# A change to a kernel

A Trainium2 kernel in raw Bass. Each change is traced through the code before it is run; then its result is given, and at the end why.

## The inputs

From the reference program:

~~~python
kernel_name = 'mk_conv_preact_d1_conv_nchw256_r2_d849b3'
_drawn_inputs = setup_inputs
def setup_inputs(seed: int=0):
    np.random.seed(seed)
    _w = jnp.asarray
    def _rec_inputs():
        import jax
        import jax.numpy as jnp
        _gk = jax.random.key(seed)
        x = -0.0002091 + 1 * jax.random.normal(jax.random.fold_in(_gk, 1), (32, 128, 56, 56), jnp.float32)
        return x
    x = _rec_inputs()
    def _L0_conv_setup():
        import jax, jax.numpy as jnp
        import numpy as np
        THRESHOLD = 0.05
        def _quantize(weight, Wp, Wn):
            max_val = jnp.max(jnp.abs(weight))
            safe_max = jnp.where(max_val > 0, max_val, jnp.ones_like(max_val))
            w_norm = jnp.where(max_val > 0, weight / safe_max, weight)
            delta = THRESHOLD * jnp.max(jnp.abs(w_norm))
            tern = jnp.where(w_norm > delta, 1.0, jnp.where(w_norm < -delta, -1.0, 0.0)).astype(weight.dtype)
            wq = jnp.where(tern > 0, Wp[0] * tern, jnp.where(tern < 0, Wn[0] * tern, tern))
            return wq
        key = jax.random.key(seed)
        k1, k2, k3 = jax.random.split(key, 3)
        x = jax.random.normal(k1, (32, 128, 56, 56), dtype=jnp.float32)
        weight = jax.random.normal(k2, (128, 128, 3, 3), dtype=jnp.float32) * 0.05
        bias = jax.random.normal(k3, (128,), dtype=jnp.float32) * 0.01
        Wp = jnp.ones((1,), dtype=jnp.float32)
        Wn = jnp.ones((1,), dtype=jnp.float32)
        return {'x': x, 'weight': weight, 'bias': bias, 'Wp': Wp, 'Wn': Wn}
    _L0_conv_all = _L0_conv_setup()
    _L0_conv_in = {k: v for k, v in _L0_conv_all.items() if k in ('weight', 'bias', 'Wp', 'Wn')}
    del _L0_conv_all
    return {'x': x, 'L0_conv_weight': _L0_conv_in['weight'], 'L0_conv_bias': _L0_conv_in['bias'], 'L0_conv_Wp': _L0_conv_in['Wp'], 'L0_conv_Wn': _L0_conv_in['Wn']}
def setup_inputs(seed=0):
    import zlib
    import numpy as np
    out = dict(_drawn_inputs(seed))
    spreads = {}
    factors = {'L0_conv_bias': 174.019}
    for name, (base, spread) in spreads.items():
        noise = np.random.default_rng([zlib.crc32(name.encode()), seed]).standard_normal(out[name].shape)
        drawn = base * np.exp(spread * noise) if base else spread * noise
        out[name] = jnp.asarray(drawn.astype(out[name].dtype))
    for name, factor in factors.items():
        out[name] = (out[name] * factor).astype(out[name].dtype)
    return out
~~~

## The kernel

This version passes the check below. Parts that the changes do not touch are left out, as marked.

~~~python
from contextlib import ExitStack
import concourse.bass as bass
from concourse import mybir
P = 128
GROUPS = 32
EPS = 1e-5
THRESHOLD = 0.05
NORM_SCALE = 256.0
VAR_SCALE = (NORM_SCALE / 2) ** -2
X_BUFS = 4
HALVES = 2
C, D, A, B = range(4)
EVEN, ODD = range(2)
BANKS = 4
VAR_COL, MEAN_COL = 510, 511
HI, LO = range(2)
PSUM_BANK = 512
WARM_UP = 6
TURNS = (0.5, -0.5, -1.0)
ALU = mybir.AluOpType
ACT = mybir.ActivationFunctionType
F16 = mybir.dt.float16
F32 = mybir.dt.float32
I32 = mybir.dt.int32
AX_X = mybir.AxisListType.X
def conv_preact_kernel(nc, x, weight, bias, wp, wn, out):
    N_IMG, CH, H, W = x.shape
    TAPS = 3
    PAIRS = W // 2
    ROWS = H // HALVES
    COLS = ROWS * PAIRS
    BANK_ROWS = H // BANKS
    BANK_COLS = BANK_ROWS * PAIRS
    FIRST_ROWS = ROWS + 1
    GROUP_N = CH // GROUPS * H * W
# ... lines 36 to 40 left out
    with ExitStack() as ctx:
        def sb(name, shape, dt=F32):
            return ctx.enter_context(nc.sbuf_tensor(name, shape, dt))
        def sem(name):
            return ctx.enter_context(nc.semaphore(name))
        x_sb = [sb(f"x{b}", [P, H, W]) for b in range(X_BUFS)]
        plane = [sb(f"plane{j}", [P, H, PAIRS]) for j in range(4)]
        other_c = sb("other_c", [P, H, PAIRS])
        parts = sb("parts", [P, 2, 4, 2, H, PAIRS], F16)
        c_sb = sb("c_sb", [P, BANKS, BANK_ROWS, PAIRS])
# ... lines 51 to 59 left out
        group_mean = sb("group_mean", [P, P])
# ... lines 61 to 70 left out
        eps_sb = sb("eps_sb", [P, 1])
        neg_eps_sb = sb("neg_eps_sb", [P, 1])
        root_of_zero = sb("root_of_zero", [P, 1])
        out_scale = sb("out_scale", [P, 2, 2])
        sums = sb("sums", [P, X_BUFS, 2])
        first_sum = sb("first_sum", [P, 1])
        negmean = sb("negmean", [P, X_BUFS])
        neg2mean = sb("neg2mean", [P, X_BUFS])
        neg_var = sb("neg_var", [P, X_BUFS])
        std = sb("std", [P, X_BUFS])
        rstd0 = sb("rstd0", [P, X_BUFS])
        newton = sb("newton", [P, X_BUFS])
        norm_scale = sb("norm_scale", [P, X_BUFS])
        even_ps = ctx.enter_context(nc.psum_tensor("even_rows", [P, BANKS * PSUM_BANK], F32))
        odd_ps = ctx.enter_context(nc.psum_tensor("odd_rows", [P, BANKS * PSUM_BANK], F32))
        STATS_BANK = (BANKS - 1) * PSUM_BANK
        var_ps = odd_ps[:, STATS_BANK + VAR_COL:STATS_BANK + VAR_COL + 1]
        stats_ps = odd_ps[:, STATS_BANK + VAR_COL:STATS_BANK + MEAN_COL + 1]
        mean_ps = odd_ps[:, STATS_BANK + MEAN_COL:STATS_BANK + MEAN_COL + 1]
        def product_ps(odd, b0=0, b1=BANKS):
            banks = (odd_ps if odd else even_ps)[:].rearrange("p (b c) -> p b c", c=PSUM_BANK)
            return banks[:, b0:b1, 0:BANK_COLS].rearrange("p b (r w) -> p b r w", w=PAIRS)
# ... lines 93 to 113 left out
        sum_ready = sem("sum_ready")
        mean_summed = sem("mean_summed")
        negmean_ready = sem("negmean_ready")
        sumsq_ready = sem("sumsq_ready")
        var_summed = sem("var_summed")
        var_ready = sem("var_ready")
        std_ready = sem("std_ready")
        rstd_ready = sem("rstd_ready")
        newton_ready = sem("newton_ready")
        scale_of_x_ready = sem("scale_of_x_ready")
        edges_ready = sem("edges_ready")
        plane_ready = [sem(f"plane_ready{j}") for j in range(4)]
        hi_ready = [sem(f"hi_ready{j}") for j in range(4)]
        lo_ready = [sem(f"lo_ready{j}") for j in range(4)]
        product_done = [sem(f"product_done{j}") for j in range(4)]
        c_ready = sem("c_ready")
        d_ready = sem("d_ready")
        even_done = sem("even_done")
# ... lines 132 to 138 left out
        def wait(eng, s, value):
            if not (isinstance(value, int) and value <= 0):
                eng.wait_ge(s, value)
# ... lines 142 to 147 left out
            def count(self, per=1, plus=0):
                return self.q * (per * X_BUFS) + (self.j * per + plus)
            def half(self, h, per=1, plus=0):
                return self.count(HALVES * per, h * per + plus)
        def slots(p, eng, emit, ahead=3):
# ... lines 153 to 166 left out
        def plane_of(img, j):
            return other_c if j == C and img.pair else plane[j]
        def sum_of(img):
            k = (img.buf - 1) % X_BUFS
            return sums[:, k, 1:2]
        def b_slice(img):
            return slice(img.buf, img.buf + 1)
        def part(img, j, which):
            return parts[:, img.pair, j, which]
        def first_rows(t, h):
            return t[:, h * FIRST_ROWS:FIRST_ROWS + h * (H - FIRST_ROWS), :]
# ... lines 178 to 255 left out
        def _(pool):
# ... lines 257 to 272 left out
            def run(p):
                def difference_b(img, h):
                    rows = slice(h * ROWS, (h + 1) * ROWS)
                    even = columns(x_sb[img.buf], EVEN)
                    ins = nc.gpsimd.tensor_tensor(plane[B][:, rows, 0:PAIRS - 1], even[:, rows, 0:PAIRS - 1],
                                                  even[:, rows, 1:], ALU.subtract)
                    if h:
                        ins.then_inc(plane_ready[B], 1)
                def first_half_b(img, now):
                    pool.wait_ge(x_loaded[img.buf], img.turn * 32 + 32)
                    wait(pool, lo_ready[B], img.count())
                    if now:
                        wait(pool, product_done[A], now.half(1, 1, 1))
                        if now.j:
                            pool.wait_ge(lo_ready[C], img.count(plus=1))
                    else:
                        pool.wait_ge(var_ready, img.count(plus=1))
                    difference_b(img, 0)
                def second_half_b(img, prev):
                    if prev:
                        wait(pool, product_done[B], prev.half(1, 1, 1))
                        pool.wait_ge(lo_ready[D], img.count(plus=1))
                    else:
                        pool.wait_ge(plane_ready[A], img.count(plus=1))
                    difference_b(img, 1)
                def add_residual(img, h):
                    written = img.count(plus=1)
                    if not isinstance(written, int):
                        written = pool.to_reg(written)
                    pool.wait_ge(consts_ready, 2 + len(TURNS))
                    pool.wait_ge(even_done, written)
                    pool.wait_ge(odd_done, written)
                    y = y_sb[img.buf][:, ROWS * h:ROWS * (h + 1), :].rearrange("p h w -> p (h w)")
                    of = (out_dram if p else x_dram)[img.count(plus=-p * N_IMG)][:, h * 2 * COLS:(h + 1) * 2 * COLS]
                    pool.dma_start(y, of, accum_op=ALU.add).then_inc(residual_added[img.buf][h], 16)
                def emit(prev, now, nxt, far):
                    if now:
                        second_half_b(now, prev)
                    if prev and now:
                        add_residual(prev, 0)
                        if nxt or p:
                            add_residual(prev, 1)
                    if nxt:
                        first_half_b(nxt, now)
                slots(p, pool, emit)
            run(0)
            pool.wait_ge(flag_ready, 1)
            with pool.If(pool.value_load(differ[0:1, 0:1], min_val=0, max_val=1) != 0):
                run(1)
        @block.scalar
        def _(act):
# ... lines 324 to 329 left out
            def run(p):
                def copy_c(img):
                    if p == 0:
                        act.wait_ge(scale_ready, 1)
                        act.wait_ge(bias_loaded, 16)
                    act.wait_ge(product_done[C], img.half(HALVES - 1, 1, 1))
                    wait(act, odd_done, img.count())
                    nc.scalar.activation(c_sb[:], product_ps(EVEN), ACT.Identity, bias=(no_bias if p else bias_sb)[:, 0:1],
                                         scale=out_scale[:, p, 0:1]).then_inc(c_ready, 1)
                def copy_d(img):
                    act.wait_ge(product_done[D], img.half(HALVES - 1, 1, 1))
                    wait(act, even_done, img.count())
                    nc.scalar.activation(d_sb[:], product_ps(ODD), ACT.Identity, bias=(no_bias if p else bias_sb)[:, 0:1],
                                         scale=out_scale[:, p, 1:2]).then_inc(d_ready, 1)
                def make_hi(img, j):
                    act.wait_ge(scale_of_x_ready, img.count(plus=1))
                    act.wait_ge(plane_ready[j], img.count(plus=1))
                    if j in (A, B):
                        act.wait_ge(edges_ready, img.count(plus=1))
                    wait(act, product_done[j], img.count(HALVES, -HALVES))
                    nc.scalar.activation(part(img, j, HI), plane_of(img, j)[:], ACT.Copy,
                                         scale=norm_scale[:, b_slice(img)]).then_inc(hi_ready[j], 1)
                def centre(img):
                    act.wait_ge(sum_ready, img.count(plus=1))
                    act.wait_ge(negmean_ready, img.count(plus=1))
                    c = plane_of(img, C)
                    nc.scalar.activation(c[:], c[:], ACT.Identity,
                                         bias=neg2mean[:, b_slice(img)]).then_inc(plane_ready[C], 1)
                def make_first_hi(img):
                    act.wait_ge(scale_of_x_ready, img.count(plus=1))
                    act.wait_ge(plane_ready[C], img.count(plus=1))
                    wait(act, product_done[C], img.count(HALVES, -HALVES))
                    for h, ready in ((0, half_hi_ready), (1, hi_ready[C])):
                        nc.scalar.activation(first_rows(part(img, C, HI), h), first_rows(plane_of(img, C), h), ACT.Copy,
                                             scale=norm_scale[:, b_slice(img)]).then_inc(ready, 1)
                def take_mean(img):
                    if img.j in (0, 2, 3):
                        act.wait_ge(mean_summed, 3 * p + max(img.j, 1))
                    else:
                        act.wait_ge(var_summed, img.count())
                    b = b_slice(img)
                    nc.scalar.activation(neg2mean[:, b], mean_ps, ACT.Copy, scale=2.0)
                    nc.scalar.activation(negmean[:, b], mean_ps, ACT.Copy).then_inc(negmean_ready, 1)
                def edges(img):
                    act.wait_ge(negmean_ready, img.count(plus=1))
                    for j in (A, B):
                        wait(act, lo_ready[j], img.count())
                    xs, bias = x_sb[img.buf], negmean[:, b_slice(img)]
                    nc.scalar.activation(plane[A][:, :, 0], xs[:, :, 1], ACT.Identity, bias=bias)
                    nc.scalar.activation(plane[B][:, :, PAIRS - 1], xs[:, :, W - 2], ACT.Identity,
                                         bias=bias).then_inc(edges_ready, 1)
                def sum_squares(img):
                    act.wait_ge(negmean_ready, img.count(plus=1))
                    nc.scalar.activation(junk[:], x_sb[img.buf][:].rearrange("p h w -> p (h w)"), ACT.Square,
                                         bias=negmean[:, b_slice(img)],
                                         accum_out=sums[:, img.buf, 0:1]).then_inc(sumsq_ready, 1)
                def root(img):
                    act.wait_ge(var_summed, img.count(plus=1))
                    variance(img)
                    nc.scalar.activation(std[:, b_slice(img)], var_ps, ACT.Sqrt, bias=eps_sb[:],
                                         scale=-VAR_SCALE).then_inc(std_ready, 1)
                def variance(img):
                    nc.scalar.activation(neg_var[:, b_slice(img)], var_ps, ACT.Identity, bias=neg_eps_sb[:],
                                         scale=VAR_SCALE).then_inc(var_ready, 1)
                def emit(prev, now, nxt, far):
                    first_slot, second_slot = not now and not prev, now and not prev
                    third_slot = prev and prev.j == 0
                    if first_slot:
                        take_mean(nxt)
                        sum_squares(nxt)
# ... lines 400 to 413 left out
                        make_hi(nxt, C)
                        make_hi(nxt, D)
                        edges(nxt)
                    elif third_slot:
                        take_mean(nxt)
                        sum_squares(nxt)
                        copy_c(now)
                        make_hi(now, A)
                        root(nxt)
                        make_hi(now, B)
                        copy_d(now)
                        centre(nxt)
                        make_hi(nxt, C)
                        take_mean(far)
                        centre(far)
                        make_hi(nxt, D)
                        edges(nxt)
                        make_hi(nxt, A)
                        sum_squares(far)
                    elif now:
                        make_hi(now, B)
                        if nxt and prev.j != 1:
                            centre(nxt)
                        if nxt:
                            root(nxt)
                        if far:
                            take_mean(far)
                        copy_c(now)
                        copy_d(now)
                        if nxt:
                            make_hi(nxt, C)
                            make_hi(nxt, D)
                            edges(nxt)
                            make_hi(nxt, A)
                        if far:
                            sum_squares(far)
                slots(p, act, emit)
            run(0)
            act.wait_ge(flag_ready, 1)
            with act.If(act.value_load(differ[0:1, 0:1], min_val=0, max_val=1) != 0):
                for h in range(HALVES):
                    act.wait_ge(y_stored[1][h], N_IMG // X_BUFS * 16)
                act.dma_start(w_raw, weight.rearrange("o i h w -> o (i h w)")).then_inc(w_loaded, 16)
                run(1)
        @block.vector
        def _(dve):
# ... lines 460 to 493 left out
            def run(p):
# ... lines 495 to 502 left out
                def make_c(img):
                    dve.wait_ge(x_loaded[img.buf], img.turn * 32 + 32)
                    wait(dve, lo_ready[C], img.count(plus=-1))
                    xs = x_sb[img.buf]
                    nc.vector.scalar_tensor_tensor(plane_of(img, C)[:], columns(xs, EVEN), 1.0, columns(xs, ODD), ALU.mult, ALU.add,
                                                   accum_out=sum_of(img)).then_inc(sum_ready, 1)
# ... lines 509 to 529 left out
                def make_d(img):
                    plane_free(img, D)
                    xs = x_sb[img.buf]
                    nc.vector.tensor_tensor(plane[D][:], columns(xs, ODD), columns(xs, EVEN),
                                            ALU.subtract).then_inc(plane_ready[D], 1)
                def make_a(img):
                    plane_free(img, A)
                    odd = columns(x_sb[img.buf], ODD)
                    nc.vector.tensor_tensor(plane[A][:, :, 1:], odd[:, :, 1:], odd[:, :, 0:PAIRS - 1],
                                            ALU.subtract).then_inc(plane_ready[A], 1)
                def first_rstd(img):
                    b = b_slice(img)
                    dve.wait_ge(std_ready, img.count(plus=1))
                    nc.vector.reciprocal(rstd0[:, b], std[:, b]).then_inc(rstd_ready, 1)
                def newton_factor(img):
                    b = b_slice(img)
                    dve.wait_ge(rstd_ready, img.count(plus=1))
                    nc.vector.tensor_scalar(newton[:, b], rstd0[:, b], rstd0[:, b], neg_var[:, b],
                                            ALU.mult, ALU.mult).then_inc(newton_ready, 1)
                def scale_of_x(img):
                    b = b_slice(img)
                    dve.wait_ge(newton_ready, img.count(plus=1))
                    nc.vector.tensor_scalar(norm_scale[:, b], newton[:, b], 3.0, rstd0[:, b],
                                            ALU.add, ALU.mult).then_inc(scale_of_x_ready, 1)
                def rstd_of_x(img):
                    first_rstd(img)
                    newton_factor(img)
                    scale_of_x(img)
                def make_lo(img, j):
                    dve.wait_ge(hi_ready[j], img.count(plus=1))
                    nc.vector.scalar_tensor_tensor(part(img, j, LO), plane_of(img, j)[:], norm_scale[:, b_slice(img)],
                                                   part(img, j, HI), ALU.mult, ALU.subtract).then_inc(lo_ready[j], 1)
                def make_first_lo(img):
                    for h, hi, lo in ((0, half_hi_ready, half_lo_ready), (1, hi_ready[C], lo_ready[C])):
                        dve.wait_ge(hi, p + 1 if h == 0 else img.count(plus=1))
                        nc.vector.scalar_tensor_tensor(first_rows(part(img, C, LO), h), first_rows(plane_of(img, C), h),
                                                       norm_scale[:, b_slice(img)], first_rows(part(img, C, HI), h),
                                                       ALU.mult, ALU.subtract).then_inc(lo, 1)
                def output_rows(img, odd):
                    prod, other, ready, done = ((A, d_sb, d_ready, even_done), (B, c_sb, c_ready, odd_done))[odd]
                    dve.wait_ge(product_done[prod], img.half(HALVES - 1, 1, 1))
                    dve.wait_ge(ready, img.count(plus=1))
                    for h in range(HALVES):
                        wait(dve, y_stored[img.buf][h], img.turn * 16)
                    nc.vector.scalar_tensor_tensor(columns_of(y_sb[img.buf], 0, BANKS, odd), product_ps(odd),
                                                   out_scale[:, p, 0:1], other[:], ALU.mult, ALU.add).then_inc(done, 1)
# ... lines 576 to 588 left out
                def last_output_rows(img, b0, b1, odd, done):
                    prod, other = ((A, d_sb), (B, c_sb))[odd]
                    if b1 % 2:
                        dve.wait_ge(last_bank_done[odd], p + 1)
                    else:
                        dve.wait_ge(product_done[prod], img.half(b1 // 2 - 1, 1, 1))
                    dve.wait_ge(last_residual, 4 * p + 2 * (b0 // 2) + odd + 1)
                    wait(dve, y_stored[img.buf][b0 // 2], img.turn * 16)
                    nc.vector.scalar_tensor_tensor(columns_of(y_sb[img.buf], b0, b1, odd), product_ps(odd, b0, b1), out_scale[:, p, 0:1], other[:, b0:b1],
                                                   ALU.mult, ALU.add).then_inc(done, 1)
                def emit(prev, now, nxt, far):
                    first_slot, second_slot = not now and not prev, now and not prev
                    third_slot = prev and prev.j == 0
                    if first_slot:
                        if p == 0:
                            local_max()
# ... lines 605 to 625 left out
                        make_lo(nxt, C)
                        make_c(far)
                        make_lo(nxt, D)
                    elif now and nxt:
                        output_rows(prev, ODD)
                        if third_slot:
                            make_a(now)
                        if far:
                            make_c(far)
                        make_lo(now, A)
                        first_rstd(nxt)
                        make_d(nxt)
                        newton_factor(nxt)
                        make_lo(now, B)
                        scale_of_x(nxt)
                        make_a(nxt)
                        make_lo(nxt, C)
                        output_rows(now, EVEN)
                        make_lo(nxt, D)
                    elif now:
                        output_rows(prev, ODD)
                        make_lo(now, A)
                        make_lo(now, B)
                        if p == 0:
                            add_half_residual(prev)
                        for odd in (EVEN, ODD):
# ... lines 652 to 657 left out
                        last_output_rows(now, 2, 3, ODD, last_rows_done[ODD])
                        last_output_rows(now, 3, 4, EVEN, even_done)
                        last_output_rows(now, 3, 4, ODD, odd_done)
                slots(p, dve, emit)
            run(0)
            with dve.If(dve.value_load(differ[0:1, 0:1], min_val=0, max_val=1) != 0):
                negative_weights()
                run(1)
        @block.tensor
        def _(pe):
            def run(p):
# ... lines 669 to 671 left out
                def turn_weights(of):
                    pe.wait_ge(w_ternary, p + 1)
                    taps = {C: ((0, 0), (1, 0), (2, 0)), D: ((0, 1), (1, 0), (2, 1)), A: ((0, 2),), B: ((2, 2),)}
                    for j in of:
# ... lines 676 to 680 left out
                        ins.then_inc(w_turned, 1)
                def warm_up():
                    for _ in range(WARM_UP):
                        nc.tensor.matmul(odd_ps[:, 0:TAPS * P], turn[:, 0],
                                         turn[:].rearrange("p k c -> p (k c)"), start=True, stop=True)
                def sum_first_mean(img):
                    pe.wait_ge(sum_ready, img.count(plus=1))
                    nc.tensor.matmul(mean_ps, group_mean[:], first_sum[:], start=True, stop=False)
                    nc.tensor.matmul(mean_ps, group_mean[:], sum_of(img), start=False,
                                     stop=True).then_inc(mean_summed, 1)
                def sum_mean(img, start):
                    pe.wait_ge(sum_ready, img.count(plus=1))
                    nc.tensor.matmul(mean_ps, group_mean[:], sum_of(img), start=start, stop=True,
                                     skip_group_check=not start).then_inc(mean_summed, 1)
                def sum_stats(img, ahead):
                    pe.wait_ge(sumsq_ready, img.count(plus=1))
                    if ahead:
                        pe.wait_ge(sum_ready, ahead.count(plus=1))
                        nc.tensor.matmul(stats_ps, group_mean[:], sums[:, img.buf, :], start=True,
                                         stop=True).then_inc(var_summed, 1)
                    else:
                        nc.tensor.matmul(var_ps, group_mean[:], sums[:, img.buf, 0:1], start=True,
                                         stop=True).then_inc(var_summed, 1)
                def sum_var(img, start):
                    pe.wait_ge(sumsq_ready, img.count(plus=1))
                    nc.tensor.matmul(var_ps, group_mean[:], sums[:, img.buf, 0:1], start=start, stop=True,
                                     skip_group_check=not start).then_inc(var_summed, 1)
                def multiply(img, prod, b, done=None):
                    odd = prod in (D, B)
                    for kh, which in ((1, HI), (0, HI), (0, LO), (2, HI), (2, LO), (1, LO)):
# ... lines 711 to 719 left out
                        ins.then_inc(done, 1)
                def emit(prev, now, nxt, far):
                    first_slot, second_slot = not now and not prev, now and not prev
                    third_slot = prev and prev.j == 0
                    if first_slot:
                        wait(pe, odd_done, nxt.count())
                        wait(pe, even_done, nxt.count())
                        if p == 0:
                            turn_max()
                        sum_first_mean(nxt)
                        pe.wait_ge(negmean_ready, nxt.count(plus=1))
                        turn_weights((C, D))
                        sum_stats(nxt, far)
                        pe.wait_ge(std_ready, nxt.count(plus=1))
                        pe.wait_ge(negmean_ready, far.count(plus=1))
                        turn_weights((A, B))
                        warm_up()
                    if second_slot:
                        pe.wait_ge(w_ready, 4 * p + 2)
                    if now:
                        if second_slot:
                            pe.wait_ge(half_lo_ready, p + 1)
                        else:
                            pe.wait_ge(lo_ready[C], now.count(plus=1))
                        wait(pe, even_done, now.count())
                        multiply(now, C, 0)
                        multiply(now, C, 1)
                        if second_slot:
                            pe.wait_ge(lo_ready[C], now.count(plus=1))
                        multiply(now, C, 2)
                        multiply(now, C, 3)
                        wait(pe, odd_done, now.count())
                        if third_slot:
                            sum_mean(nxt, start=True)
                        pe.wait_ge(lo_ready[D], now.count(plus=1))
                        multiply(now, D, 0)
                        if nxt and not second_slot and not third_slot:
                            sum_stats(nxt, far)
                        multiply(now, D, 1)
                        if second_slot:
                            pe.wait_ge(w_ready, 4 * p + 4)
                        multiply(now, D, 2)
                        if second_slot:
                            sum_var(nxt, start=True)
                        if third_slot:
                            pe.wait_ge(negmean_ready, nxt.count(plus=1))
                            sum_var(nxt, start=False)
                        if nxt:
                            pe.wait_ge(std_ready, nxt.count(plus=1))
                        if far and not second_slot and not third_slot:
                            pe.wait_ge(negmean_ready, far.count(plus=1))
                        multiply(now, D, 3)
                        pe.wait_ge(lo_ready[A], now.count(plus=1))
                        pe.wait_ge(c_ready, now.count(plus=1))
                        multiply(now, A, 0)
                        multiply(now, A, 1)
                        if nxt:
                            multiply(now, A, 2)
                            multiply(now, A, 3)
                        pe.wait_ge(lo_ready[B], now.count(plus=1))
                        pe.wait_ge(d_ready, now.count(plus=1))
                        if third_slot:
                            sum_mean(far, start=False)
                        multiply(now, B, 0)
                        multiply(now, B, 1)
                        if not nxt:
                            multiply(now, A, 2, done=last_bank_done[EVEN])
                        multiply(now, B, 2, done=None if nxt else last_bank_done[ODD])
                        if not nxt:
                            multiply(now, A, 3)
                        if third_slot:
                            pe.wait_ge(negmean_ready, far.count(plus=1))
                        multiply(now, B, 3)
                slots(p, pe, emit)
            pe.wait_ge(consts_ready, 2 + len(TURNS))
# ... lines 795 to 798 left out
_INS = ['x', 'L0_conv_weight', 'L0_conv_bias', 'L0_conv_Wp', 'L0_conv_Wn']
def kernel(**inputs):
# ... lines 801 to 806 left out
    for name in _INS:
        a = _np.ascontiguousarray(inputs[name])
        arrays[f"in_{name}_dram"] = a
        args.append(nc.dram_tensor(f"in_{name}_dram", a.shape, _mybir.dt.from_np(a.dtype), kind="ExternalInput").ap())
    shape = inputs['x'].shape
    args.append(nc.dram_tensor("out_0_dram", shape, _mybir.dt.float32, kind="ExternalOutput").ap())
# ... lines 813 to 816 left out
~~~

## The check

Each version is built for the chip and then run in the instruction-level simulator with its race detector on. The run must end, and the outputs must be finite and agree with the reference within bounds. A version can fail by a data race, a semaphore race, a deadlock, NaN or inf, wrong values, a read of memory that it has not written, or a refusal by the build. The simulator fills memory that was never written with NaN and refuses most reads of bytes that still belong to an earlier tile.

## Change 1, to the kernel above

~~~diff
--- before.py
+++ after.py
@@ -44,7 +44,9 @@
         def sem(name):
             return ctx.enter_context(nc.semaphore(name))
         x_sb = [sb(f"x{b}", [P, H, W]) for b in range(X_BUFS)]
-        plane = [sb(f"plane{j}", [P, H, PAIRS]) for j in range(4)]
+        plane_c, plane_d = sb("plane_c", [P, H, PAIRS]), sb("plane_d", [P, H, PAIRS])
+        planes_ab = sb("planes_ab", [P, 2, H, PAIRS])
+        plane = [plane_c, plane_d, planes_ab[:, 0], planes_ab[:, 1]]
         other_c = sb("other_c", [P, H, PAIRS])
         parts = sb("parts", [P, 2, 4, 2, H, PAIRS], F16)
         c_sb = sb("c_sb", [P, BANKS, BANK_ROWS, PAIRS])
@@ -84,9 +86,14 @@
         even_ps = ctx.enter_context(nc.psum_tensor("even_rows", [P, BANKS * PSUM_BANK], F32))
         odd_ps = ctx.enter_context(nc.psum_tensor("odd_rows", [P, BANKS * PSUM_BANK], F32))
         STATS_BANK = (BANKS - 1) * PSUM_BANK
-        var_ps = odd_ps[:, STATS_BANK + VAR_COL:STATS_BANK + VAR_COL + 1]
-        stats_ps = odd_ps[:, STATS_BANK + VAR_COL:STATS_BANK + MEAN_COL + 1]
-        mean_ps = odd_ps[:, STATS_BANK + MEAN_COL:STATS_BANK + MEAN_COL + 1]
+        def stats_ps(odd, c0, c1):
+            return (odd_ps if odd else even_ps)[:, STATS_BANK + c0:STATS_BANK + c1]
+        def var_ps(img):
+            return stats_ps(0 < img.j <= X_BUFS, VAR_COL, VAR_COL + 1)
+        def mean_ps(img):
+            return stats_ps(2 < img.j <= X_BUFS + 1, MEAN_COL, MEAN_COL + 1)
+        def both_ps(img):
+            return stats_ps(0 < img.j <= X_BUFS, VAR_COL, MEAN_COL + 1)
         def product_ps(odd, b0=0, b1=BANKS):
             banks = (odd_ps if odd else even_ps)[:].rearrange("p (b c) -> p b c", c=PSUM_BANK)
             return banks[:, b0:b1, 0:BANK_COLS].rearrange("p b (r w) -> p b r w", w=PAIRS)
@@ -124,7 +131,9 @@
         edges_ready = sem("edges_ready")
         plane_ready = [sem(f"plane_ready{j}") for j in range(4)]
         hi_ready = [sem(f"hi_ready{j}") for j in range(4)]
-        lo_ready = [sem(f"lo_ready{j}") for j in range(4)]
+        lo_ready = [sem(f"lo_ready{j}") for j in range(3)]
+        lo_ready.append(lo_ready[A])
+        first_lo_ready = sem("first_lo_ready")
         product_done = [sem(f"product_done{j}") for j in range(4)]
         c_ready = sem("c_ready")
         d_ready = sem("d_ready")
@@ -278,15 +287,17 @@
                                                   even[:, rows, 1:], ALU.subtract)
                     if h:
                         ins.then_inc(plane_ready[B], 1)
-                def first_half_b(img, now):
+                def first_half_b(img, now, third):
                     pool.wait_ge(x_loaded[img.buf], img.turn * 32 + 32)
                     wait(pool, lo_ready[B], img.count())
                     if now:
                         wait(pool, product_done[A], now.half(1, 1, 1))
-                        if now.j:
-                            pool.wait_ge(lo_ready[C], img.count(plus=1))
+                        if now.j >= X_BUFS - 1 and third:
+                            pool.wait_ge(sum_ready, third.count(plus=1))
+                        elif now.j:
+                            pool.wait_ge(plane_ready[A], img.count(plus=1))
                     else:
-                        pool.wait_ge(var_ready, img.count(plus=1))
+                        pool.wait_ge(std_ready, img.count(plus=1))
                     difference_b(img, 0)
                 def second_half_b(img, prev):
                     if prev:
@@ -305,7 +316,7 @@
                     y = y_sb[img.buf][:, ROWS * h:ROWS * (h + 1), :].rearrange("p h w -> p (h w)")
                     of = (out_dram if p else x_dram)[img.count(plus=-p * N_IMG)][:, h * 2 * COLS:(h + 1) * 2 * COLS]
                     pool.dma_start(y, of, accum_op=ALU.add).then_inc(residual_added[img.buf][h], 16)
-                def emit(prev, now, nxt, far):
+                def emit(prev, now, nxt, far, third):
                     if now:
                         second_half_b(now, prev)
                     if prev and now:
@@ -313,8 +324,8 @@
                         if nxt or p:
                             add_residual(prev, 1)
                     if nxt:
-                        first_half_b(nxt, now)
-                slots(p, pool, emit)
+                        first_half_b(nxt, now, third)
+                slots(p, pool, emit, ahead=4)
             run(0)
             pool.wait_ge(flag_ready, 1)
             with pool.If(pool.value_load(differ[0:1, 0:1], min_val=0, max_val=1) != 0):
@@ -363,13 +374,13 @@
                         nc.scalar.activation(first_rows(part(img, C, HI), h), first_rows(plane_of(img, C), h), ACT.Copy,
                                              scale=norm_scale[:, b_slice(img)]).then_inc(ready, 1)
                 def take_mean(img):
-                    if img.j in (0, 2, 3):
-                        act.wait_ge(mean_summed, 3 * p + max(img.j, 1))
+                    if img.j in (0, 2):
+                        act.wait_ge(mean_summed, 2 * p + 1 + img.j // 2)
                     else:
                         act.wait_ge(var_summed, img.count())
                     b = b_slice(img)
-                    nc.scalar.activation(neg2mean[:, b], mean_ps, ACT.Copy, scale=2.0)
-                    nc.scalar.activation(negmean[:, b], mean_ps, ACT.Copy).then_inc(negmean_ready, 1)
+                    nc.scalar.activation(neg2mean[:, b], mean_ps(img), ACT.Copy, scale=2.0)
+                    nc.scalar.activation(negmean[:, b], mean_ps(img), ACT.Copy).then_inc(negmean_ready, 1)
                 def edges(img):
                     act.wait_ge(negmean_ready, img.count(plus=1))
                     for j in (A, B):
@@ -385,15 +396,13 @@
                                          accum_out=sums[:, img.buf, 0:1]).then_inc(sumsq_ready, 1)
                 def root(img):
                     act.wait_ge(var_summed, img.count(plus=1))
-                    variance(img)
-                    nc.scalar.activation(std[:, b_slice(img)], var_ps, ACT.Sqrt, bias=eps_sb[:],
+                    b = b_slice(img)
+                    nc.scalar.activation(neg_var[:, b], var_ps(img), ACT.Identity, bias=neg_eps_sb[:],
+                                         scale=VAR_SCALE).then_inc(var_ready, 1)
+                    nc.scalar.activation(std[:, b], var_ps(img), ACT.Sqrt, bias=eps_sb[:],
                                          scale=-VAR_SCALE).then_inc(std_ready, 1)
-                def variance(img):
-                    nc.scalar.activation(neg_var[:, b_slice(img)], var_ps, ACT.Identity, bias=neg_eps_sb[:],
-                                         scale=VAR_SCALE).then_inc(var_ready, 1)
                 def emit(prev, now, nxt, far):
                     first_slot, second_slot = not now and not prev, now and not prev
-                    third_slot = prev and prev.j == 0
                     if first_slot:
                         take_mean(nxt)
                         sum_squares(nxt)
@@ -414,39 +423,40 @@
                         make_hi(nxt, C)
                         make_hi(nxt, D)
                         edges(nxt)
-                    elif third_slot:
-                        take_mean(nxt)
-                        sum_squares(nxt)
+                    elif now and now.j < X_BUFS:
+                        if now.j == 1:
+                            take_mean(nxt)
+                            sum_squares(nxt)
+                            make_hi(now, A)
+                        make_hi(now, B)
+                        centre(nxt)
                         copy_c(now)
-                        make_hi(now, A)
                         root(nxt)
-                        make_hi(now, B)
+                        take_mean(far)
                         copy_d(now)
-                        centre(nxt)
                         make_hi(nxt, C)
-                        take_mean(far)
-                        centre(far)
                         make_hi(nxt, D)
                         edges(nxt)
                         make_hi(nxt, A)
                         sum_squares(far)
                     elif now:
-                        make_hi(now, B)
-                        if nxt and prev.j != 1:
-                            centre(nxt)
                         if nxt:
                             root(nxt)
                         if far:
                             take_mean(far)
+                        if nxt:
+                            centre(nxt)
+                        make_hi(now, B)
                         copy_c(now)
+                        if far:
+                            sum_squares(far)
+                        if nxt:
+                            make_hi(nxt, C)
                         copy_d(now)
                         if nxt:
-                            make_hi(nxt, C)
                             make_hi(nxt, D)
                             edges(nxt)
                             make_hi(nxt, A)
-                        if far:
-                            sum_squares(far)
                 slots(p, act, emit)
             run(0)
             act.wait_ge(flag_ready, 1)
@@ -544,21 +554,30 @@
                 def newton_factor(img):
                     b = b_slice(img)
                     dve.wait_ge(rstd_ready, img.count(plus=1))
-                    nc.vector.tensor_scalar(newton[:, b], rstd0[:, b], rstd0[:, b], neg_var[:, b],
-                                            ALU.mult, ALU.mult).then_inc(newton_ready, 1)
+                    dve.wait_ge(var_ready, img.count(plus=1))
+                    nc.vector.scalar_tensor_tensor(newton[:, b], neg_var[:, b], rstd0[:, b], rstd0[:, b],
+                                                   ALU.mult, ALU.mult).then_inc(newton_ready, 1)
                 def scale_of_x(img):
                     b = b_slice(img)
                     dve.wait_ge(newton_ready, img.count(plus=1))
-                    nc.vector.tensor_scalar(norm_scale[:, b], newton[:, b], 3.0, rstd0[:, b],
-                                            ALU.add, ALU.mult).then_inc(scale_of_x_ready, 1)
+                    nc.vector.scalar_tensor_tensor(norm_scale[:, b], newton[:, b], 3.0, rstd0[:, b],
+                                                   ALU.add, ALU.mult).then_inc(scale_of_x_ready, 1)
                 def rstd_of_x(img):
                     first_rstd(img)
                     newton_factor(img)
                     scale_of_x(img)
                 def make_lo(img, j):
                     dve.wait_ge(hi_ready[j], img.count(plus=1))
+                    first_a = j == A
                     nc.vector.scalar_tensor_tensor(part(img, j, LO), plane_of(img, j)[:], norm_scale[:, b_slice(img)],
-                                                   part(img, j, HI), ALU.mult, ALU.subtract).then_inc(lo_ready[j], 1)
+                                                   part(img, j, HI), ALU.mult,
+                                                   ALU.subtract).then_inc(first_lo_ready if first_a else lo_ready[j], 1)
+                def make_lo_ab(img):
+                    dve.wait_ge(hi_ready[A], img.count(plus=1))
+                    dve.wait_ge(hi_ready[B], img.count(plus=1))
+                    hi, lo = [parts[:, img.pair, A:B + 1, which] for which in (HI, LO)]
+                    nc.vector.scalar_tensor_tensor(lo, planes_ab[:], norm_scale[:, b_slice(img)], hi, ALU.mult,
+                                                   ALU.subtract).then_inc(lo_ready[A], 1)
                 def make_first_lo(img):
                     for h, hi, lo in ((0, half_hi_ready, half_lo_ready), (1, hi_ready[C], lo_ready[C])):
                         dve.wait_ge(hi, p + 1 if h == 0 else img.count(plus=1))
@@ -596,9 +615,8 @@
                     wait(dve, y_stored[img.buf][b0 // 2], img.turn * 16)
                     nc.vector.scalar_tensor_tensor(columns_of(y_sb[img.buf], b0, b1, odd), product_ps(odd, b0, b1), out_scale[:, p, 0:1], other[:, b0:b1],
                                                    ALU.mult, ALU.add).then_inc(done, 1)
-                def emit(prev, now, nxt, far):
+                def emit(prev, now, nxt, far, third):
                     first_slot, second_slot = not now and not prev, now and not prev
-                    third_slot = prev and prev.j == 0
                     if first_slot:
                         if p == 0:
                             local_max()
@@ -626,26 +644,38 @@
                         make_lo(nxt, C)
                         make_c(far)
                         make_lo(nxt, D)
-                    elif now and nxt:
+                    elif now and now.j < X_BUFS:
                         output_rows(prev, ODD)
-                        if third_slot:
+                        if now.j == 1:
                             make_a(now)
-                        if far:
-                            make_c(far)
-                        make_lo(now, A)
+                        make_c(far)
+                        make_lo_ab(now)
                         first_rstd(nxt)
                         make_d(nxt)
                         newton_factor(nxt)
-                        make_lo(now, B)
+                        make_a(nxt)
+                        scale_of_x(nxt)
+                        output_rows(now, EVEN)
+                        make_lo(nxt, C)
+                        if now.j == X_BUFS - 1:
+                            make_c(third)
+                        make_lo(nxt, D)
+                    elif now and nxt:
+                        output_rows(prev, ODD)
+                        first_rstd(nxt)
+                        make_d(nxt)
+                        newton_factor(nxt)
+                        make_lo_ab(now)
                         scale_of_x(nxt)
                         make_a(nxt)
+                        if third:
+                            make_c(third)
                         make_lo(nxt, C)
                         output_rows(now, EVEN)
                         make_lo(nxt, D)
                     elif now:
                         output_rows(prev, ODD)
-                        make_lo(now, A)
-                        make_lo(now, B)
+                        make_lo_ab(now)
                         if p == 0:
                             add_half_residual(prev)
                         for odd in (EVEN, ODD):
@@ -658,7 +688,7 @@
                         last_output_rows(now, 2, 3, ODD, last_rows_done[ODD])
                         last_output_rows(now, 3, 4, EVEN, even_done)
                         last_output_rows(now, 3, 4, ODD, odd_done)
-                slots(p, dve, emit)
+                slots(p, dve, emit, ahead=4)
             run(0)
             with dve.If(dve.value_load(differ[0:1, 0:1], min_val=0, max_val=1) != 0):
                 negative_weights()
@@ -685,26 +715,21 @@
                                          turn[:].rearrange("p k c -> p (k c)"), start=True, stop=True)
                 def sum_first_mean(img):
                     pe.wait_ge(sum_ready, img.count(plus=1))
-                    nc.tensor.matmul(mean_ps, group_mean[:], first_sum[:], start=True, stop=False)
-                    nc.tensor.matmul(mean_ps, group_mean[:], sum_of(img), start=False,
+                    nc.tensor.matmul(mean_ps(img), group_mean[:], first_sum[:], start=True, stop=False)
+                    nc.tensor.matmul(mean_ps(img), group_mean[:], sum_of(img), start=False,
                                      stop=True).then_inc(mean_summed, 1)
-                def sum_mean(img, start):
+                def sum_mean(img):
                     pe.wait_ge(sum_ready, img.count(plus=1))
-                    nc.tensor.matmul(mean_ps, group_mean[:], sum_of(img), start=start, stop=True,
-                                     skip_group_check=not start).then_inc(mean_summed, 1)
+                    nc.tensor.matmul(mean_ps(img), group_mean[:], sum_of(img), start=True, stop=True).then_inc(mean_summed, 1)
                 def sum_stats(img, ahead):
                     pe.wait_ge(sumsq_ready, img.count(plus=1))
                     if ahead:
                         pe.wait_ge(sum_ready, ahead.count(plus=1))
-                        nc.tensor.matmul(stats_ps, group_mean[:], sums[:, img.buf, :], start=True,
+                        nc.tensor.matmul(both_ps(img), group_mean[:], sums[:, img.buf, :], start=True,
                                          stop=True).then_inc(var_summed, 1)
                     else:
-                        nc.tensor.matmul(var_ps, group_mean[:], sums[:, img.buf, 0:1], start=True,
+                        nc.tensor.matmul(var_ps(img), group_mean[:], sums[:, img.buf, 0:1], start=True,
                                          stop=True).then_inc(var_summed, 1)
-                def sum_var(img, start):
-                    pe.wait_ge(sumsq_ready, img.count(plus=1))
-                    nc.tensor.matmul(var_ps, group_mean[:], sums[:, img.buf, 0:1], start=start, stop=True,
-                                     skip_group_check=not start).then_inc(var_summed, 1)
                 def multiply(img, prod, b, done=None):
                     odd = prod in (D, B)
                     for kh, which in ((1, HI), (0, HI), (0, LO), (2, HI), (2, LO), (1, LO)):
@@ -720,7 +745,7 @@
                         ins.then_inc(done, 1)
                 def emit(prev, now, nxt, far):
                     first_slot, second_slot = not now and not prev, now and not prev
-                    third_slot = prev and prev.j == 0
+                    late_stats = now and now.j < X_BUFS
                     if first_slot:
                         wait(pe, odd_done, nxt.count())
                         wait(pe, even_done, nxt.count())
@@ -730,46 +755,54 @@
                         pe.wait_ge(negmean_ready, nxt.count(plus=1))
                         turn_weights((C, D))
                         sum_stats(nxt, far)
+                        turn_weights((A, B))
+                        warm_up()
                         pe.wait_ge(std_ready, nxt.count(plus=1))
                         pe.wait_ge(negmean_ready, far.count(plus=1))
-                        turn_weights((A, B))
-                        warm_up()
                     if second_slot:
                         pe.wait_ge(w_ready, 4 * p + 2)
                     if now:
+                        wait(pe, even_done, now.count())
+                        if nxt and not late_stats:
+                            sum_stats(nxt, far)
+                        if now.j == 1:
+                            sum_mean(nxt)
                         if second_slot:
                             pe.wait_ge(half_lo_ready, p + 1)
                         else:
                             pe.wait_ge(lo_ready[C], now.count(plus=1))
-                        wait(pe, even_done, now.count())
                         multiply(now, C, 0)
                         multiply(now, C, 1)
                         if second_slot:
                             pe.wait_ge(lo_ready[C], now.count(plus=1))
                         multiply(now, C, 2)
+                        if nxt and not late_stats:
+                            pe.wait_ge(std_ready, nxt.count(plus=1))
+                        if far and not late_stats:
+                            pe.wait_ge(negmean_ready, far.count(plus=1))
+                        if now.j == 1:
+                            pe.wait_ge(negmean_ready, nxt.count(plus=1))
                         multiply(now, C, 3)
                         wait(pe, odd_done, now.count())
-                        if third_slot:
-                            sum_mean(nxt, start=True)
                         pe.wait_ge(lo_ready[D], now.count(plus=1))
                         multiply(now, D, 0)
-                        if nxt and not second_slot and not third_slot:
-                            sum_stats(nxt, far)
                         multiply(now, D, 1)
                         if second_slot:
                             pe.wait_ge(w_ready, 4 * p + 4)
+                        if late_stats and now.j:
+                            sum_stats(nxt, far)
                         multiply(now, D, 2)
                         if second_slot:
-                            sum_var(nxt, start=True)
-                        if third_slot:
-                            pe.wait_ge(negmean_ready, nxt.count(plus=1))
-                            sum_var(nxt, start=False)
-                        if nxt:
+                            sum_stats(nxt, None)
+                        if late_stats:
                             pe.wait_ge(std_ready, nxt.count(plus=1))
-                        if far and not second_slot and not third_slot:
-                            pe.wait_ge(negmean_ready, far.count(plus=1))
+                            if now.j:
+                                pe.wait_ge(negmean_ready, far.count(plus=1))
                         multiply(now, D, 3)
-                        pe.wait_ge(lo_ready[A], now.count(plus=1))
+                        if second_slot:
+                            pe.wait_ge(first_lo_ready, p + 1)
+                        else:
+                            pe.wait_ge(lo_ready[A], now.count(plus=1))
                         pe.wait_ge(c_ready, now.count(plus=1))
                         multiply(now, A, 0)
                         multiply(now, A, 1)
@@ -778,8 +811,6 @@
                             multiply(now, A, 3)
                         pe.wait_ge(lo_ready[B], now.count(plus=1))
                         pe.wait_ge(d_ready, now.count(plus=1))
-                        if third_slot:
-                            sum_mean(far, start=False)
                         multiply(now, B, 0)
                         multiply(now, B, 1)
                         if not nxt:
@@ -787,8 +818,6 @@
                         multiply(now, B, 2, done=None if nxt else last_bank_done[ODD])
                         if not nxt:
                             multiply(now, A, 3)
-                        if third_slot:
-                            pe.wait_ge(negmean_ready, far.count(plus=1))
                         multiply(now, B, 3)
                 slots(p, pe, emit)
             pe.wait_ge(consts_ready, 2 + len(TURNS))
~~~

### Trace

1. Hunks in order.
- `plane`: A and B become the two halves of `planes_ab`; C and D stay separate tensors.
- `var_ps`, `mean_ps`, `both_ps` become functions that pick bank 3 of `even_ps` or `odd_ps` by `img.j`.
- `lo_ready` has three semaphores, with B aliased to A; `first_lo_ready` is new.
- Pool: `first_half_b` waits on `sum_ready` of `third`, `plane_ready[A]` or `std_ready`; `ahead=4`.
- Scalar: `take_mean` has new thresholds, `variance` is folded into `root`, and the slot orders change.
- Vector: `newton_factor` and `scale_of_x` use `scalar_tensor_tensor`, `make_lo_ab` is new, the branch `now.j < X_BUFS` is new, `make_c(third)` appears, and `ahead=4`.
- Tensor: the stats matmuls move; `sum_var` and the third-slot blocks go.

2. Shapes. `planes_ab[:]` is [128, 2, 56, 28]. `parts[:, img.pair, A:B + 1, which]` has the same shape, with an outer step of 2*56*28 = 3136 elements. `output_rows` already passes four-dimensional operands to the same instruction, and everything in `make_lo_ab` is in SBUF at equal start partitions. The total space does not grow. Legal.

3. Does the shared `lo_ready[A]` count one per image? Image 0 goes through `make_lo`, where A increments `first_lo_ready` and B increments `lo_ready[B]`, the same object as `lo_ready[A]`: value 1. The second-slot calls themselves are in left-out lines. Later images add one in `make_lo_ab`. For image 1, `edges` waits for 1, then for image 2 it waits for 2. The tensor queue waits for `first_lo_ready >= p + 1` before A of image 0. Counts agree.

4. Does `make_lo_ab` overwrite LO parts still being multiplied? It waits for `hi_ready[A]` and `hi_ready[B]`. Each `make_hi` waited for `product_done[j]` at `img.count(HALVES, -HALVES)`, which is the end of image img-2, the last user of that pair. It reads plane B after the Pool through `plane_ready[B]` inside `make_hi`. Closed by those waits.

5. Newton: old `rstd0*rstd0*neg_var`, new `neg_var*rstd0*rstd0`; then `(newton+3)*rstd0` as before. `neg_var` is covered by the added `var_ready` wait. The value is unchanged apart from rounding.

6. Stats banks by image.
- First slot: `both_ps(0)` is even; `mean_ps(0)` and `mean_ps(1)` are even.
- now=0: `var_ps(1)` is odd.
- now=1: `mean_ps(2)` is even, through `sum_mean`; `both_ps(2)` is odd and `mean_ps(3)` is odd.
- now=2: odd for var 3 and mean 4.
- now=3: odd for var 4 and mean 5.
- now=4: `both_ps(5)` is even and `mean_ps(6)` is even.

Writer and reader agree every time. `mean_summed` gets two per pass, and images 0 and 2 wait for 2p+1 and 2p+2.

7. Can a stats matmul meet an open group or a reader in bank 3? In now=1, `sum_mean(nxt)` follows the `even_done` wait, and `negmean_ready` is awaited before `multiply(now, C, 3)`. In late slots `sum_stats` sits between D1 and D2, after `odd_done`, and `std_ready` and `negmean_ready` precede D3. In steady slots it follows `even_done`, and both waits precede C3. The Trainium skill's PSUM page says collisions go by bank and quadrant; these waits keep bank 3 single-user. The moved `turn_weights((A, B))` depends on `turned_ps`, which is left out.

8. Centre counts: images 2, 3 and 4 are centred in slots 1, 2 and 3, one each, after the `take_mean` one slot earlier (image 2 in its own slot). No image is centred twice.

9. Order of `make_c` on the vector queue: images 0 and 1 early, image 2 in slot 0, images 3, 4 and 5 as `far` in slots 1 to 3, then image 6 as `third` in slot 3, then `third` in later slots. Which plane does it write, and what does it await? `plane_of` alternates by `img.pair`, so image k reuses the C plane of k-2. The line is `wait(dve, lo_ready[C], img.count(plus=-1))`: image k waits for `lo_ready[C] >= k-1`, that is, LO of images 0 to k-2.

10. Slot now=1: `make_c(far)` with far=3 needs 2. `make_lo(nxt, C)` of image 1 ran in slot 0, after image 0's `make_first_lo`: value 2. Met. Slot now=2: far=4 needs 3, and slot 1 ended with LO C of image 2. Met. Slot now=3: far=5 needs 4, met. At its end the code reads `make_lo(nxt, C)` (image 4, value 5) and then `make_c(third)` with third=6, needing 5. Met.

11. Slot now=4 takes `elif now and nxt:`. Its lines in order are `output_rows(prev, ODD)`, `first_rstd(nxt)`, `make_d(nxt)`, `newton_factor(nxt)`, `make_lo_ab(now)`, `scale_of_x(nxt)`, `make_a(nxt)`, then `if third: make_c(third)`, then `make_lo(nxt, C)`. Here nxt=5 and third=7. `make_c(7)` needs `lo_ready[C] >= 6`. The value is 5, from images 0 to 4. The sixth increment is `make_lo(5, C)`, the next line on the same vector queue, behind the wait.

12. Can anything else raise it? `lo_ready[C]` is incremented by `make_lo` with j=C and by the second half of `make_first_lo`, both vector code. `make_first_lo` counts image 0 once, since its first half goes to `half_lo_ready`. `make_lo_ab` raises only `lo_ready[A]`, and the alias joins only A and B. So no other engine supplies the sixth increment.

13. Is the wait skipped? The `wait` helper drops it only for integer values <= 0; 6, or a register value, is kept. Is `third` absent? With 32 images and `ahead=4` on the vector engine, image 7 exists when now=4. `slots` is left out, so the exact loop entry is unseen, but the relation holds for any steady image n: `make_c(n+3)` needs n+2, while LO C has run for images 0 to n, n+1 in all. The shortage does not depend on where the loop begins.

14. Consequence: the vector queue stops before `make_c(7)`. Scalar can produce `hi_ready[C]` for image 5, but nothing drains it. The tensor queue for image 5 waits for `lo_ready[C] >= 6`, and the Pool waits for `sum_ready` of image 7. Nothing releases the vector engine. Had the wait been weaker, plane C of image 5 would have been overwritten before its LO was made.

15. Weighing. The parts unioning, alias, stats banks and Newton rewrite all close. The left-out `turned_ps` leaves only a possible collision. The self-wait on the vector queue in the first steady slot is certain on every schedule: the run is expected to hang around image 4, with no output completed for later images.

Verdict before the run: it deadlocks (chance of passing: 3 in 100).

### Result

The version deadlocked.

~~~text
DeadlockException: Deadlock detected!
simulate(): machine quiescent with 12 timeline(s) still parked — deadlock:
  Core 0: DVE waits for an instruction of its own.
  The program has branches, so an instruction said to be still to come may never run.
  Core 0: DVE is stuck at I-2406 (TensorScalarPtr, kernel.py:517): lo_ready0 (Sem157) is 5 and must be >= 6. DVE I-2408 (TensorScalarPtr, kernel.py:572) would add 1, but comes 1 instruction after this wait, on the same engine; 18 more instructions would add to it.
  Core 0: SP is stuck at I-157 (EventSemaphore, just before kernel.py:204): plane_ready3 (Sem152) is 5 and must be >= 6. PL I-643 (TensorTensor, kernel.py:286) adds 1 on each pass of its loop, and PL is stuck in that loop at I-678; 19 more instructions would add to it.
  Core 0: 
~~~

## Trying a fix

Step 11 found it: DVE stands at `lo_ready0`, 5 against 6, and the supplier, `I-2408`, is one instruction behind the wait at `I-2406`. A repair must issue `make_lo(nxt, C)` before `make_c(third)`; the wait itself protects plane C and stays.

~~~diff
--- before.py
+++ after.py
@@ -669,7 +669,7 @@
                         scale_of_x(nxt)
                         make_a(nxt)
+                        make_lo(nxt, C)
                         if third:
                             make_c(third)
-                        make_lo(nxt, C)
                         output_rows(now, EVEN)
                         make_lo(nxt, D)
~~~

In slot now=4 the LO of image 5 raises the count to 6, which `make_c(7)` needs, and the same holds in each later steady slot. The sum of `third` still precedes the next slot's `sum_stats`, and the Pool's wait on it closes no cycle in the printed lines. No count or space changes. The remaining risk is a later fault in the loop or tail that the hang hid, or in left-out `plane_free` and load waits. Chance of passing: 84 in 100.

The patched version passed the check.

The run confirms that with `make_lo(nxt, C)` above `if third:` the kernel ends, without a race and with right values; the patched version was not run on a chip. The patch cures the fault: the wait stays, and its increment is now issued first. It adds no order that the wait did not already ask for and keeps the rest of the change. The tail's `make_lo_ab` and the Pool's `third` wait needed no mending.

## Why change 1 failed

The rule is in `make_c`: `wait(dve, lo_ready[C], img.count(plus=-1))` asks, for image k, for the C LO parts of images 0 to k-2, because images k and k-2 share a C plane. Before the change the slot called `make_c(far)`: image now+2 needs now+1, already present when the slot begins. The Trainium skill's PSUM page calls the VectorE queue strict FIFO, so a chip would hang at the same wait.

The trace in hindsight. The forecast before the run was right. Step 11 decided it, with step 12 closing other sources of the increment and step 13 the chance that the wait is skipped.

Step 14 is false at "the tensor queue for image 5 waits for `lo_ready[C] >= 6`". The changed slot begins with `wait(pe, even_done, now.count())`, so it first needs `even_done` >= 5. That fifth increment is `output_rows(4, EVEN)`, which stands behind the stuck vector wait, and the count is 4.

Step 7 is also false for slot now=0, where `late_stats` holds too. There `sum_stats(nxt, None)` stands between D2 and D3, and only `std_ready` is awaited before D3. That matmul writes no mean, so `negmean_ready` is not needed and bank 3 is still protected.

Step 3 rested on left-out second-slot calls, and step 13 on the unseen `slots`. The doubt about `turned_ps` in step 7 did not decide this failure, and the patched version passed with the moved `turn_weights((A, B))` in place.

To carry over. When a change makes an instruction run one image further ahead on an in-order queue, recount its wait for the new image and check that the increment it needs is not issued later on that same queue.
